# A change to a kernel

A Trainium2 kernel in Tile. Each change is traced through the code before it is run; then its result is given, and at the end why.

## The inputs

From the reference program:

~~~python
kernel_name = 'mk_prb_d1_jaxref_r4_37ef63'
_drawn_inputs = setup_inputs
def setup_inputs(seed: int=0):
    np.random.seed(seed)
    _w = jnp.asarray
    def _L0_attn_setup():
        import jax, jax.numpy as jnp
        import numpy as np
        B, S, E, H = (4, 1024, 256, 16)
        D = E // H
        def _xavier(key, out_f, in_f):
            lim = float(np.sqrt(6.0 / (in_f + out_f)))
            return jax.random.uniform(key, (out_f, in_f), jnp.float32, -lim, lim)
        def _feature_map(t):
            return jax.nn.elu(t) + 1.0
        key = jax.random.key(seed)
        ks = jax.random.split(key, 9)
        x = jax.random.normal(ks[0], (B, S, E), jnp.float32)
        Wq = _xavier(ks[1], E, E)
        Wk = _xavier(ks[2], E, E)
        Wv = _xavier(ks[3], E, E)
        Wo = _xavier(ks[4], E, E)
        bq = jnp.zeros((E,), jnp.float32)
        bk = jnp.zeros((E,), jnp.float32)
        bv = jnp.zeros((E,), jnp.float32)
        bo = jnp.zeros((E,), jnp.float32)
        return {'x': x, 'Wq': Wq, 'bq': bq, 'Wk': Wk, 'bk': bk, 'Wv': Wv, 'bv': bv, 'Wo': Wo, 'bo': bo}
    _L0_attn_in = _L0_attn_setup()
    def _L0_ffn_setup():
        import jax, jax.numpy as jnp
        import numpy as np
        N, T, D = (4, 1024, 256)
        NUM_EXPERTS = 8
        EXPERT_CAP = 2.0
        MLP_RATIO = 4
        HIDDEN = MLP_RATIO * D
        key = jax.random.key(seed)
        k1, k2, k3, k4 = jax.random.split(key, 4)
        x = jax.random.normal(k1, (N, T, D), dtype=jnp.float32)
        gate_w = jax.random.truncated_normal(k2, -2.0, 2.0, (D, NUM_EXPERTS), dtype=jnp.float32) * 0.02
        w1 = jax.random.normal(k3, (NUM_EXPERTS, D, HIDDEN), dtype=jnp.float32) * 0.02
        w2 = jax.random.normal(k4, (NUM_EXPERTS, HIDDEN, D), dtype=jnp.float32) * 0.02
        return {'x': x, 'gate_w': gate_w, 'w1': w1, 'w2': w2}
    _L0_ffn_in = _L0_ffn_setup()
    _d = {'L0_attn_x': _L0_attn_in['x'], 'L0_attn_Wq': _L0_attn_in['Wq'], 'L0_attn_bq': _L0_attn_in['bq'], 'L0_attn_Wk': _L0_attn_in['Wk'], 'L0_attn_bk': _L0_attn_in['bk'], 'L0_attn_Wv': _L0_attn_in['Wv'], 'L0_attn_bv': _L0_attn_in['bv'], 'L0_attn_Wo': _L0_attn_in['Wo'], 'L0_attn_bo': _L0_attn_in['bo'], 'L0_ffn_gate_w': _L0_ffn_in['gate_w'], 'L0_ffn_w1': _L0_ffn_in['w1'], 'L0_ffn_w2': _L0_ffn_in['w2']}
    _x0 = _d['L0_attn_x']
    _d['L0_attn_x'] = jax.random.normal(jax.random.fold_in(jax.random.key(seed), 1), (16, 1024, 256), dtype=_x0.dtype)
    del _x0
    return _d
def setup_inputs(seed=0):
    import zlib
    import numpy as np
    out = dict(_drawn_inputs(seed))
    spreads = {'L0_attn_bq': (0.0, 0.8),
     'L0_attn_bk': (0.0, 0.8),
     'L0_attn_bv': (0.0, 0.1),
     'L0_attn_bo': (0.0, 0.1)}
    factors = {'L0_attn_Wq': 7.54, 'L0_attn_Wk': 4.179}
    for name, (base, spread) in spreads.items():
        noise = np.random.default_rng([zlib.crc32(name.encode()), seed]).standard_normal(out[name].shape)
        drawn = base * np.exp(spread * noise) if base else spread * noise
        out[name] = jnp.asarray(drawn.astype(out[name].dtype))
    for name, factor in factors.items():
        out[name] = (out[name] * factor).astype(out[name].dtype)
    return out
~~~

## The kernel

This version passes the check below. Parts that the changes do not touch are left out, as marked.

~~~python
from contextlib import ExitStack
import concourse.bass as bass
import concourse.tile as tile
from concourse import mybir
from concourse.masks import make_identity
from concourse._compat import with_exitstack
F32 = mybir.dt.float32
BF16 = mybir.dt.bfloat16
U32 = mybir.dt.uint32
AF = mybir.ActivationFunctionType
ALU = mybir.AluOpType
AX = mybir.AxisListType
P = 128
LN_EPS = 1e-5
Z_EPS = 1e-6
HD = 16
CAP = 2.0
@with_exitstack
def tile_linear_attn_expert_choice_moe(
    ctx: ExitStack,
    tc: tile.TileContext,
    x: bass.AP,
# ... lines 23 to 34 left out
):
    nc = tc.nc
    B, S, E = x.shape
    NE = gate_w.shape[1]
    HID = w1.shape[2]
    NJ = S // P
    NC = E // P
    NH = HID // P
    K = int(CAP * S / NE)
    NS = K // P
    NHALF = S // 512
    G0 = 4
    G1 = G0 + (B - G0) // 2
    GROUPS = [range(0, G0), range(G0, G1), range(G1, B)]
    ROWS = [len(g) * NE for g in GROUPS]
    SPAN = [32, 64, 64]
    XR = E + NE
    ROUNDS = K // 8
    const = ctx.enter_context(tc.tile_pool(name="const", bufs=1))
    dram = ctx.enter_context(tc.tile_pool(name="dram", bufs=1, space=bass.MemoryType.DRAM))
    psum = ctx.enter_context(tc.tile_pool(name="psum", bufs=8, space=bass.MemoryType.PSUM))
    wpool = ctx.enter_context(tc.tile_pool(name="wpool", bufs=2))
    kpool = ctx.enter_context(tc.tile_pool(name="kpool", bufs=1))
    gpool = ctx.enter_context(tc.tile_pool(name="gpool", bufs=3))
    def bank(name):
        return psum.tile([P, 512], F32, tag="bank", name=name)
    xg = [dram.tile([S, XR], F32, tag=f"xg{b}", name=f"xg{b}") for b in range(B)]
    acc = [dram.tile([S, E], F32, tag=f"acc{b}", name=f"acc{b}") for b in range(B)]
    xa = [dram.tile([S, E], F32, tag=f"xa{b}", name=f"xa{b}") for b in range(B)]
    ident = const.tile([P, P], F32, name="ident")
    make_identity(nc, ident)
    mask = const.tile([P, P // HD, HD], F32, name="mask")
    nc.gpsimd.memset(mask, 1.0)
    nc.gpsimd.affine_select(
        out=mask, in_=mask, compare_op=ALU.is_ge, fill=0.0, base=0,
        pattern=[[-HD, P // HD], [0, HD]], channel_multiplier=1,
    )
    nc.gpsimd.affine_select(
        out=mask, in_=mask, compare_op=ALU.is_ge, fill=0.0, base=HD - 1,
        pattern=[[HD, P // HD], [0, HD]], channel_multiplier=-1,
    )
    maskf = mask.rearrange("p a b -> p (a b)")
    ones = const.tile([P, P], F32, name="ones")
    nc.gpsimd.memset(ones, 1.0)
    mhalf = const.tile([P, NJ], F32, name="mhalf")
    nc.gpsimd.memset(mhalf, -0.5)
    KG = E + NE
    wq_sb = const.tile([P, NC, E], F32, name="wq_sb")
    wkg_sb = const.tile([P, NC, KG], F32, name="wkg_sb")
    wv_sb = const.tile([P, NC, E], F32, name="wv_sb")
    wo_sb = const.tile([P, NC, E], F32, name="wo_sb")
    bqc = const.tile([P, NC], F32, name="bqc")
    bq_sb = const.tile([P, E], F32, name="bq_sb")
    bk_sb = const.tile([P, KG], F32, name="bk_sb")
    bv_sb = const.tile([P, NC], F32, name="bv_sb")
    bo_sb = const.tile([P, E], F32, name="bo_sb")
    def load_first_weights():
        nc.scalar.dma_start(wkg_sb[:, :, 0:E], wkT.rearrange("(c p) o -> p c o", p=P))
        nc.scalar.dma_start(wkg_sb[:, :, E:KG], gate_w.rearrange("(c p) e -> p c e", p=P))
        nc.gpsimd.memset(bk_sb[:, E:KG], 0.0)
        nc.scalar.dma_start(bk_sb[:, 0:E], bk.partition_broadcast(P))
    def load_other_weights():
        nc.sync.dma_start(wq_sb, wqT.rearrange("(c p) o -> p c o", p=P))
        nc.sync.dma_start(bqc, bq)
        nc.sync.dma_start(wv_sb, wvT.rearrange("(c p) o -> p c o", p=P))
        nc.sync.dma_start(wo_sb, woT.rearrange("(c p) o -> p c o", p=P))
        nc.sync.dma_start(bv_sb, bv.rearrange("(c p) -> p c", p=P))
        nc.sync.dma_start(bo_sb, bo.partition_broadcast(P))
    def add_one():
        nc.gpsimd.tensor_scalar(bk_sb[:, 0:E], bk_sb[:, 0:E], 1.0, None, ALU.add)
    def spread_bq(diag):
        for c in range(NC):
            nc.vector.tensor_scalar(diag[:, c, :], ident, bqc[:, c : c + 1], None, ALU.mult)
        pb = bank("pb")
        nc.tensor.matmul(
            pb[:, 0:E], ones, diag.rearrange("p c f -> p (c f)"), start=True, stop=True
        )
        nc.vector.tensor_scalar(bq_sb, pb[:, 0:E], 1.0, None, ALU.add)
    def load_w1(g, e):
        w1_sb = wpool.tile([P, NC, HID], F32, tag="w1", name=f"w1_{g}_{e}")
        wq4 = w1[e].rearrange("(q c i) f -> q i c f", q=4, c=NC)
        for q in range(4):
            nc.sync.dma_start(w1_sb[32 * q : 32 * q + 32, :, :], wq4[q])
        return w1_sb
    def load_w2(pool, g, e):
        halves = []
        for i in range(2):
            half = pool.tile([P, NH // 2, E], F32, tag=f"w2{i}", name=f"w2{i}_{g}_{e}", bufs=1)
            nc.sync.dma_start(
                half, w2[e].rearrange("(i c p) d -> i p c d", i=2, p=P)[i]
            )
            halves.append(half)
        return halves
    HALF = S // 2
    probs = [
        kpool.tile([P, NJ // 2, 2, SPAN[h]], F32, tag=f"probs{h}", name=f"probs{h}")
        for h in range(3)
    ]
    for h in range(3):
        if SPAN[h] > ROWS[h]:
            nc.gpsimd.memset(probs[h][:, :, :, ROWS[h] :], 0.0)
    idxT = [
        kpool.tile([P, NS, ROWS[h]], U32, tag=f"idxT{h}", name=f"idxT{h}") for h in range(3)
    ]
    def row_of(b):
        h = next(h for h in range(3) if b in GROUPS[h])
        return h, (b - GROUPS[h].start) * NE
    def topk(h):
        r0, at, m = ROWS[h], SPAN[h], 2 * SPAN[h]
        buf = kpool.tile([P, HALF + 2 * K], F32, tag="cur", name=f"cur{h}")
        cur = buf[0:m, 0:HALF]
# ... lines 146 to 153 left out
        idx = kpool.tile([m, K], U32, tag="idx", name=f"idx{h}")
        top = kpool.tile([m, K], F32, tag="top", name=f"top{h}")
# ... lines 156 to 167 left out
        idf = kpool.tile([m, K], F32, tag="idf", name=f"idf{h}")
        nc.vector.tensor_copy(idf, idx)
        bv, bi = buf[0:r0, HALF : HALF + K], buf[0:r0, HALF + K : HALF + 2 * K]
        nc.vector.tensor_copy(bv, top[at : at + r0, ::-1])
        nc.vector.tensor_scalar(bi, idf[at : at + r0, ::-1], float(HALF), None, ALU.add)
        yield
        first = idf[0:r0, :]
        nc.vector.tensor_tensor(bv, top[0:r0, :], bv, ALU.is_ge)
        nc.vector.tensor_tensor(first, first, bi, ALU.subtract)
        yield
        nc.vector.tensor_tensor(first, first, bv, ALU.mult)
        nc.vector.tensor_tensor(first, first, bi, ALU.add)
        yield
        pi = bank(f"pi{h}")
# ... lines 182 to 190 left out
    def advance(gen, n):
        for _ in range(n):
            if gen is not None:
                next(gen, None)
    def index(e, b0, q):
        b = b0 + q // NS
        h, r0 = row_of(b)
        return b, idxT[h][:, q % NS, r0 + e : r0 + e + 1]
    NQ = 2 * NS
    def gather(h, e, b0):
        rows = gpool.tile([P, NQ, XR], F32, tag="rows", name=f"rows{e}_{b0}")
        for q in range(NQ):
            b, ix = index(e, b0, q)
            nc.gpsimd.indirect_dma_start(
                out=rows[:, q, :], out_offset=None, in_=xg[b],
                in_offset=bass.IndirectOffsetOnAxis(ap=ix, axis=0),
            )
        return rows
    def attention(xpool, apool, tpool, zpool, first_units):
        zero = zpool.tile([P, 2 * E], F32, name="zero")
        nc.gpsimd.memset(zero, 0.0)
        class Batch:
            def __init__(self, b):
                self.b = b
        def load_x(t):
            t.x = [
                xpool.tile([P, NJ // 2, E], F32, tag="x", name=f"x{t.b}_{g}", bufs=4)
                for g in range(2)
            ]
            for g in range(2):
                nc.sync.dma_start(
                    t.x[g],
                    x[t.b].rearrange("(j p) d -> p j d", p=P)[:, 4 * g : 4 * g + 4, :],
                )
        def new_stats(t):
            t.st = tpool.tile([P, NJ, 6], F32, tag="st", name=f"st{t.b}")
            t.mv = tpool.tile([P, NJ, 2], F32, tag="mv", name=f"mv{t.b}")
            t.var = tpool.tile([P, NJ], F32, tag="var", name=f"var{t.b}")
            t.rstd = tpool.tile([P, NJ], F32, tag="rstd", name=f"rstd{t.b}")
            t.nm = tpool.tile([P, NJ], F32, tag="nm", name=f"nm{t.b}")
        def moments(t, j):
            nc.vector.bn_stats(out=t.st[:, j, :], in_=t.x[j // 4][:, j % 4, :])
        def deviations(t, js):
            for j in range(js.start, js.stop):
                nc.vector.bn_aggr(out=t.mv[:, j, :], in_=t.st[:, j, :])
            nc.vector.tensor_scalar(t.nm[:, js], t.mv[:, js, 0], -1.0, None, ALU.mult)
            nc.gpsimd.tensor_scalar(t.var[:, js], t.mv[:, js, 1], LN_EPS, None, ALU.add)
            nc.gpsimd.tensor_tensor(t.rstd[:, js], t.var[:, js], mhalf[:, js], ALU.pow)
            nc.gpsimd.tensor_tensor(t.nm[:, js], t.nm[:, js], t.rstd[:, js], ALU.mult)
        def new_xn(t):
            t.xn = xpool.tile([P, NJ, XR], F32, tag="xn", name=f"xn{t.b}", bufs=3)
        def normalize(t, js, shared=False):
            for j in range(js.start, js.stop):
                row, xrow = t.xn[:, j, 0:E], t.x[j // 4][:, j % 4, :]
                if shared and j % 2:
# ... lines 246 to 248 left out
                    )
                else:
                    nc.scalar.activation(
                        row, xrow, AF.Identity,
                        scale=t.rstd[:, j : j + 1], bias=t.nm[:, j : j + 1],
                    )
        def transpose_x(t, g):
            if g == 0:
                t.xnT = xpool.tile([P, NC, S], F32, tag="xnT", name=f"xnT{t.b}")
            for c in range(NC):
                pt = bank(f"xt{t.b}_{g}_{c}")
                for j in range(4):
                    nc.tensor.transpose(
                        pt[:, j * P : (j + 1) * P],
                        t.xn[:, 4 * g + j, c * P : (c + 1) * P],
                        ident,
                    )
                nc.scalar.copy(t.xnT[:, c, g * 512 : (g + 1) * 512], pt)
        def key(t, j):
            if j == 0:
                t.kk = xpool.tile([P, NJ, KG], F32, tag="kk", name=f"kk{t.b}")
            pk = bank(f"pk{t.b}_{j}")
            for d in range(NC):
                nc.tensor.matmul(
                    pk[:, 0:KG], t.xnT[:, d, j * P : (j + 1) * P], wkg_sb[:, d, :],
                    start=(d == 0), stop=(d == NC - 1),
                )
            nc.vector.tensor_tensor(t.kk[:, j, :], pk[:, 0:KG], bk_sb, ALU.add)
        def exp_of(t, name, g, of):
            e = tpool.tile([P, 4, E], F32, tag="e", name=f"{name}e{t.b}_{g}", bufs=3)
            nc.scalar.activation(e, of, AF.Relu, bias=1.0, scale=-1.0)
            nc.scalar.activation(e, e, AF.Exp, scale=-1.0)
            return e
        def elu(of, e):
            nc.vector.tensor_tensor(of, of, e, ALU.max)
        def khalf(t, g):
            return t.kk[:, 4 * g : 4 * g + 4, 0:E]
        def gate_exp(t):
            lg = t.kk[:, :, E:KG]
            t.mx = tpool.tile([P, NJ], F32, tag="mx", name=f"mx{t.b}")
            nc.vector.tensor_reduce(t.mx, lg, AX.X, ALU.max)
            t.ex = tpool.tile([P, NJ, NE], F32, tag="ex", name=f"ex{t.b}")
            nc.vector.tensor_tensor(
                t.ex, lg, t.mx.unsqueeze(2).to_broadcast([P, NJ, NE]), ALU.subtract
            )
            nc.scalar.activation(t.ex, t.ex, AF.Exp)
        def gate(t):
            sm = tpool.tile([P, NJ], F32, tag="sm", name=f"sm{t.b}")
            nc.vector.tensor_reduce(sm, t.ex, AX.X, ALU.add)
            rs = tpool.tile([P, NJ], F32, tag="rs", name=f"rs{t.b}")
# ... lines 299 to 306 left out
            )
            nc.sync.dma_start(xg[t.b].rearrange("(j p) d -> p j d", p=P), t.xn)
        def key_sum(t):
            s4 = tpool.tile([P, 4, E], F32, tag="s4", name=f"s4{t.b}", bufs=1)
            nc.gpsimd.tensor_tensor(s4, t.kk[:, 0:4, 0:E], t.kk[:, 4:8, 0:E], ALU.add)
            nc.gpsimd.tensor_tensor(s4[:, 0:2, :], s4[:, 0:2, :], s4[:, 2:4, :], ALU.add)
            nc.gpsimd.tensor_tensor(s4[:, 0, :], s4[:, 0, :], s4[:, 1, :], ALU.add)
            t.s4 = s4
        def key_sum_all(t):
            ps = bank(f"ps{t.b}")
            nc.tensor.matmul(ps[:, 0:E], ones, t.s4[:, 0, :], start=True, stop=True)
            t.ks = apool.tile([P, E], F32, tag="ks", name=f"ks{t.b}", bufs=2)
            nc.scalar.copy(t.ks, ps[:, 0:E])
        def query(t, g, i):
            if g == 0 and i == 0:
                t.q = [
                    apool.tile([P, 4, E], F32, tag="q", name=f"q{t.b}_{k}", bufs=4)
# ... lines 324 to 339 left out
        def query_keys(t, g):
            qk = tpool.tile([P, 4, E], F32, tag="qk", name=f"qk{t.b}_{g}")
            nc.gpsimd.tensor_tensor(
                qk, t.q[g], t.ks.unsqueeze(1).to_broadcast([P, 4, E]), ALU.mult
            )
            return qk
        def divide(t, g, qk):
            den = tpool.tile([P, 4 * E // HD], F32, tag="den", name=f"den{t.b}_{g}")
            nc.vector.tensor_reduce(
                den, qk.rearrange("p j (h f) -> p (j h) f", f=HD), AX.X, ALU.add
            )
            nc.vector.tensor_scalar(den, den, Z_EPS, None, ALU.add)
            nc.vector.reciprocal(den, den)
            qv = t.q[g].rearrange("p j (h f) -> p (j h) f", f=HD)
            nc.gpsimd.tensor_tensor(
                qv, qv, den.unsqueeze(2).to_broadcast([P, 4 * E // HD, HD]), ALU.mult
            )
        def folded_k(t, c):
            if c == 0:
                t.pg = bank(f"pg{t.b}")
            for j in range(NJ):
                nc.tensor.matmul(
                    t.pg[:, c * E : (c + 1) * E],
                    t.xn[:, j, c * P : (c + 1) * P], t.kk[:, j, 0:E],
                    start=(j == 0), stop=(j == NJ - 1),
                )
            if c == NC - 1:
                t.gt = apool.tile([P, NC, E], F32, tag="gt", name=f"gt{t.b}", bufs=2)
                nc.scalar.copy(t.gt, t.pg.rearrange("p (c d) -> p c d", c=NC))
        def folded_v(t):
# ... lines 370 to 377 left out
            t.kv = apool.tile([P, NC, P], F32, tag="kv", name=f"kv{t.b}", bufs=2)
# ... lines 379 to 387 left out
        def folded_o(t):
            pm = bank(f"pm{t.b}")
            for c in range(NC):
                nc.tensor.matmul(
                    pm[:, c * E : (c + 1) * E], t.kv[:, c, :], wo_sb[:, c, :],
                    start=True, stop=True,
                )
            t.mo = apool.tile([P, NC, E], F32, tag="mo", name=f"mo{t.b}", bufs=2)
            nc.scalar.copy(t.mo, pm.rearrange("p (c d) -> p c d", c=NC))
        def transpose_q(t, g):
            qT = apool.tile([P, NC, 4 * P], F32, tag="qT", name=f"qT{t.b}_{g}", bufs=2)
            for c in range(NC):
                pt = bank(f"qt{t.b}_{g}_{c}")
                for j in range(4):
                    nc.tensor.transpose(
                        pt[:, j * P : (j + 1) * P], t.q[g][:, j, c * P : (c + 1) * P], ident
                    )
                nc.scalar.copy(qT[:, c, :], pt)
            return qT
        def load_residual(t, g):
            if t.b < B - 2:
                xr = apool.tile([P, 4, E], F32, tag="xr", name=f"xr{t.b}_{g}", bufs=2)
            else:
                xr = xpool.tile([P, NJ // 2, E], F32, tag="x", name=f"xr{t.b}_{g}", bufs=4)
            nc.sync.dma_start(
                xr, x[t.b].rearrange("(j p) d -> p j d", p=P)[:, 4 * g : 4 * g + 4, :]
            )
            return xr
# ... lines 416 to 429 left out
        def store_attended(t, g, xr):
            queue = nc.gpsimd if t.b >= B - 2 else nc.sync
            queue.dma_start(
                xa[t.b].rearrange("(j p) d -> p j d", p=P)[:, 4 * g : 4 * g + 4, :], xr
            )
        def clear(t):
            nc.sync.dma_start(
                acc[t.b].rearrange("(p a j) d -> p a (j d)", p=P, j=2),
                zero.unsqueeze(1).to_broadcast([P, NJ // 2, 2 * E]),
            )
        ts = [Batch(b) for b in range(B)]
        every = slice(0, NJ)
        halves = [slice(0, NJ // 2), slice(NJ // 2, NJ)]
        gens, first = {}, {}
        def step(b):
            prev = ts[b - 1] if b > 0 else None
            here = ts[b] if 0 <= b < B else None
            next_ = ts[b + 1] if b + 1 < B else None
            ahead = ts[b + 2] if b + 2 < B else None
            early = b == -1
            def top(n):
                if b >= G0 - 1:
                    advance(gens.get(0), n)
            if b + 3 < B:
                load_x(ts[b + 3])
            elif b + 3 == B:
                first["w1"] = load_w1(*first_units[0][0:2])
                first["w2"] = load_w2(wpool, *first_units[0][0:2])
            if 0 <= b - 1 < B - 2:
                prev.xr = {0: load_residual(prev, 0)}
# ... lines 460 to 486 left out
            if early:
                spread_bq(
                    tpool.tile([P, 4, E], F32, tag="qk", name="diag")[:, 0, :].rearrange(
# ... lines 490 to 502 left out
            if b == B - 1:
                advance(gens[0], 3 * ROUNDS + 4)
                first["rows"] = [gather(*u) for u in first_units]
            if here:
                query(here, 0, 1)
# ... lines 508 to 549 left out
            if b == G0 - 2:
                gens[0] = topk(0)
                next(gens[0])
        load_x(ts[0])
        load_first_weights()
        load_x(ts[1])
        load_other_weights()
        for t in ts[0:2]:
# ... lines 558 to 573 left out
        for b in range(-1, B + 1):
            step(b)
        return first, gens[1]
    ET = mybir.EngineType
    every_engine = {ET.PE, ET.DVE, ET.Activation, ET.Pool, ET.SP}
    units = [(h, e, b) for h in range(3) for e in range(NE) for b in GROUPS[h][::2]]
    with ExitStack() as actx:
        xpool = actx.enter_context(tc.tile_pool(name="xpool", bufs=2))
        apool = actx.enter_context(tc.tile_pool(name="apool", bufs=1))
        tpool = actx.enter_context(tc.tile_pool(name="tpool", bufs=2))
        zpool = actx.enter_context(tc.tile_pool(name="zpool", bufs=1))
        with tc.manual_schedule(engines=every_engine):
            first, second = attention(xpool, apool, tpool, zpool, units[0:2])
    with ExitStack() as fctx:
        fpool = fctx.enter_context(
            tc.tile_pool(name="fpool", bufs=1, reuse_waits="tile")
        )
        spool = fctx.enter_context(tc.tile_pool(name="spool", bufs=1, reuse_waits="tile"))
        hpool = fctx.enter_context(tc.tile_pool(name="hpool", bufs=2, reuse_waits="tile"))
        def quadrants(h, e, b0, rows):
            rq = hpool.tile([P, NQ, 4, E // 4], F32, tag="rq", name=f"rq{e}_{b0}")
            for a in range(4):
                for q in range(4):
                    nc.sync.dma_start(
                        rq[32 * q : 32 * q + 32, :, a, :],
                        rows[32 * a : 32 * a + 32, :, q * (E // 4) : (q + 1) * (E // 4)],
                    )
            return rq
        def transposed(h, e, b0, rq):
            xT = hpool.tile([P, NC, NQ * P], F32, tag="xT", name=f"xT{e}_{b0}")
            for c in range(NC):
                nc.vector.transpose(
                    xT[:, c, :].rearrange("p (s i) -> p s i", i=32),
                    rq.rearrange("p s a d -> p (s a) d")[:, :, 32 * c : 32 * c + 32],
                )
            return xT
        HF, HT = HID // 2, NQ * P // 2
        def weight_sums(h, e, w1_sb):
            a11, a12 = w1_sb[:, 0, 0:HF], w1_sb[:, 1, 0:HF]
            a21, a22 = w1_sb[:, 0, HF:HID], w1_sb[:, 1, HF:HID]
            ws = spool.tile([P, 4, HF], F32, tag="ws", name=f"ws{h}_{e}", bufs=2)
            s1, s2, s3, s4 = (ws[:, i, :] for i in range(4))
            todo = [
                (s1, a21, a22, ALU.add), (s2, s1, a11, ALU.subtract),
                (s3, a11, a21, ALU.subtract), (s4, a12, s2, ALU.subtract),
            ]
            return ws, [lambda t=t: nc.gpsimd.tensor_tensor(*t) for t in todo]
        def token_sums(h, e, b0, xT):
            b11, b12 = xT[:, 0, 0:HT], xT[:, 0, HT : 2 * HT]
            b21, b22 = xT[:, 1, 0:HT], xT[:, 1, HT : 2 * HT]
            ts = hpool.tile([P, 4, HT], F32, tag="ts", name=f"ts{e}_{b0}")
            t1, t2, t3, t4 = (ts[:, i, :] for i in range(4))
            nc.vector.tensor_tensor(t1, b12, b11, ALU.subtract)
            nc.vector.tensor_tensor(t2, b22, t1, ALU.subtract)
            nc.vector.tensor_tensor(t3, b22, b12, ALU.subtract)
            nc.vector.tensor_tensor(t4, b21, t2, ALU.subtract)
            return ts
        ND, EH = NH // 2, E // 2
        def out_weights(w2_sb):
            return [(w[:, :, 0:EH], w[:, :, EH:E]) for w in w2_sb]
        def out_weight_sums(h, e, w2_sb):
            (b11, b12), (b21, b22) = out_weights(w2_sb)
            wt = spool.tile([P, 4, ND, EH], F32, tag="wt", name=f"wt{h}_{e}", bufs=2)
            t1, t2, t3, t4 = (wt[:, i, :, :] for i in range(4))
            todo = [
                (t1, b12, b11, ALU.subtract), (t2, b22, t1, ALU.subtract),
                (t3, b22, b12, ALU.subtract), (t4, b21, t2, ALU.subtract),
            ]
            return wt, [lambda t=t: nc.gpsimd.tensor_tensor(*t) for t in todo]
        def both(t):
            return t.rearrange("p (j t) -> p j t", j=2)
        def gelu(out, in_):
            nc.scalar.activation(out, in_, AF.Gelu_apprx_tanh)
        class Unit:
            def __init__(self, h, e, b0):
                self.h, self.e, self.b0 = h, e, b0
                self.hT = hpool.tile([P, NH, NQ * P], F32, tag="hT", name=f"hT{e}_{b0}", bufs=1)
                self.sums = hpool.tile(
                    [P, 2, ND, HT], F32, tag="sums", name=f"sums{e}_{b0}", bufs=1
                )
            def block(self, i, t, r):
                f = i * ND + 2 * r
                return self.hT[:, f : f + 2, t * HT : (t + 1) * HT]
            def half_sum(self, k, r):
                return self.sums[:, k, 2 * r : 2 * r + 2, :]
            def temp(self, tag, r):
                return hpool.tile([P, 2, HT], F32, tag=tag, name=f"{tag}{self.e}_{self.b0}_{r}")
        def layer1(u, xT, ts, w1_sb, ws, pending, between, slot):
            def product(bk, r, w, x, start):
                for j in range(2):
                    f = 2 * r + j
                    nc.tensor.matmul(
                        bk[:, j * HT : (j + 1) * HT], w[:, f * P : (f + 1) * P], x,
                        start=start and j == 0, stop=True, skip_group_check=True,
                    )
            b11, b21, b22 = xT[:, 0, 0:HT], xT[:, 1, 0:HT], xT[:, 1, HT : 2 * HT]
            a11, a12, a22 = w1_sb[:, 0, 0:HF], w1_sb[:, 1, 0:HF], w1_sb[:, 1, HF:HID]
            s1, s2, s3, s4 = (ws[:, i, :] for i in range(4))
            t1, t2, t3, t4 = (ts[:, i, :] for i in range(4))
            kept = []
            for r in range(NH // 4):
# ... lines 675 to 678 left out
                if r:
                    gelu(c22, c22)
                product(pb, r, s2, t2, True)
                if not r:
                    slot("s1")
                u2 = u.temp("u2", r)
                nc.vector.tensor_tensor(u2, both(pb), p1, ALU.add)
                product(pc, r, s1, t1, True)
                if pending:
                    pending.pop()(between)
                product(pa, r, a12, b21, False)
                gelu(u.block(0, 0, r), both(pa))
                slot(f"s{2 + r}")
                product(pb, r, s3, t3, False)
                u3 = u.temp("u3", r)
                nc.vector.tensor_tensor(u3, both(pb), p1, ALU.add)
                c22 = u.block(1, 1, r)
                nc.vector.tensor_tensor(c22, both(pc), u3, ALU.add)
                kept.append((pb, pc, p1, u2))
            gelu(c22, c22)
            for r, (pb, pc, p1, u2) in enumerate(kept):
                product(pc, r, s4, b22, False)
                c12 = u.block(0, 1, r)
                nc.vector.tensor_tensor(c12, both(pc), u2, ALU.add)
                gelu(c12, c12)
                if r:
                    first_sum(u, 0)
                product(pb, r, a22, t4, False)
                c21 = u.block(1, 0, r)
                nc.vector.tensor_tensor(c21, both(pb), p1, ALU.add)
                gelu(c21, c21)
        def first_sum(u, r):
            nc.vector.tensor_tensor(
                u.half_sum(0, r), u.block(0, 1, r), u.block(1, 1, r), ALU.add
            )
        def second_sum(u, r):
            nc.vector.tensor_tensor(
                u.half_sum(1, r), u.half_sum(0, r), u.block(0, 0, r), ALU.subtract
            )
        def third_sum(u, r):
            nc.vector.tensor_tensor(
                u.block(0, 1, r), u.block(0, 0, r), u.block(0, 1, r), ALU.subtract
            )
        def fourth_sum(u, r):
            nc.gpsimd.tensor_tensor(
                u.half_sum(0, r), u.block(1, 0, r), u.half_sum(1, r), ALU.subtract
            )
        def layer2(u, rows, w2_sb, wt, lay_out_next, slot, more_sums):
            (b11, _), (b21, b22) = out_weights(w2_sb)
            t1, t2, t3, t4 = (wt[:, i, :, :] for i in range(4))
            def hidden(i, t):
                return u.hT[:, i * ND : (i + 1) * ND, t * HT : (t + 1) * HT]
            def product(bk, a, b, start=True):
                for k in range(NS):
                    for c in range(ND):
                        nc.tensor.matmul(
                            bk[:, k * EH : (k + 1) * EH], a[:, c, k * P : (k + 1) * P],
                            b[:, c, :], start=start and k == 0 and c == 0, stop=True,
                            skip_group_check=True,
                        )
            def two(bk):
                return bk[:, 0:E].rearrange("p (k d) -> p k d", k=NS)
            def new(k):
                return bank(f"q{k}{u.e}_{u.b0}")
            def temp(tag):
                return u.temp(tag, "y")[:, 0, :].rearrange("p (k d) -> p k d", k=NS)
            def weigh(y, t, k, cols, in_):
                q = t * NS + k
                nc.scalar.activation(
                    y[:, k, cols], in_, AF.Copy, scale=rows[:, q, E + u.e : E + u.e + 1]
                )
            def scatter(y, t, k):
                b, ix = index(u.e, u.b0, t * NS + k)
                nc.gpsimd.indirect_dma_start(
                    out=acc[b], out_offset=bass.IndirectOffsetOnAxis(ap=ix, axis=0),
                    in_=y[:, k, :], in_offset=None, compute_op=ALU.add,
                )
            y0, y1 = (
                hpool.tile([P, NS, E], F32, tag="y", name=f"y{t}{u.e}_{u.b0}", bufs=4)
                for t in range(2)
            )
            px, pw = new("x"), new("w")
            product(px, hidden(0, 0), b11)
            p1 = temp("p1")
            nc.scalar.copy(p1, two(px))
            first_sum(u, 1)
            product(pw, hidden(1, 1), t4)
            for r in range(2):
                second_sum(u, r)
            pz = new("z")
            product(pz, u.sums[:, 0, :, :], t1)
            for r in range(2):
                third_sum(u, r)
                fourth_sum(u, r)
            lay_out_next()
            py = new("y")
            product(py, u.sums[:, 1, :, :], t2)
            u2 = temp("u2")
            nc.vector.tensor_tensor(u2, two(py), p1, ALU.add)
            pv = new("v")
            product(pv, hidden(0, 1), t3)
            u3 = temp("u3")
            nc.vector.tensor_tensor(u3, two(pv), u2, ALU.add)
            nc.vector.tensor_tensor(y1[:, :, EH:E], two(pz), u3, ALU.add)
            nc.vector.tensor_tensor(y1[:, :, 0:EH], two(pw), u3, ALU.add)
            for k in range(NS):
                weigh(y1, 1, k, slice(0, E), y1[:, k, :])
            scatter(y1, 1, 0)
            if more_sums:
                more_sums()
                scatter(y1, 1, 1)
            product(px, hidden(1, 0), b21, False)
            for k in range(NS):
                weigh(y0, 0, k, slice(0, EH), px[:, k * EH : (k + 1) * EH])
            slot("s4")
            product(pz, u.sums[:, 0, :, :], b22, False)
            nc.vector.tensor_tensor(y0[:, :, EH:E], two(pz), u2, ALU.add)
            def rest(between):
                for k in range(NS):
                    weigh(y0, 0, k, slice(EH, E), y0[:, k, EH:E])
                scatter(y0, 0, 0)
                if not more_sums:
                    scatter(y1, 1, 1)
                between()
                scatter(y0, 0, 1)
            return rest
        QT = 4
        NU, LAST = len(units), 4 * QT
        class Finish:
            def __init__(self):
                self.todo = [
                    (b, slice(j, j + 2))
                    for h, e, b0 in units if e == NE - 1
                    for b in (b0 + 1, b0) for j in range(0, NJ, 2)
                ]
                self.x, self.a, self.s = {}, {}, {}
            def part(self, t, p):
                b, j = self.todo[p]
                return t[b].rearrange("(p j) d -> p j d", p=P)[:, j, :]
            def load_x(self, p):
                self.x[p] = fpool.tile([P, 2, E], F32, tag="fx", name=f"fx{p}", bufs=8)
                nc.sync.dma_start(self.x[p], self.part(xa, p))
            def load_a(self, p):
                self.a[p] = hpool.tile([P, 2, E], F32, tag="fa", name=f"fa{p}", bufs=8)
                nc.sync.dma_start(self.a[p], self.part(acc, p))
            def parts_of(self, tiles, n):
                return [
                    t.rearrange("p a b -> p (a b)")[:, 2 * E * k : 2 * E * (k + 1)]
                    .rearrange("p (j d) -> p j d", d=E)
                    for t in tiles for k in range(n)
                ]
            def load_last_x(self):
                def tile(pool, tag, shape, bufs):
                    return pool.tile(shape, F32, tag=tag, name=f"fx_{tag}", bufs=bufs)
                four, two = [P, 4, 2 * E], [P, 4, E]
                parts = self.parts_of([tile(spool, "wt", four, 2)], 4)
                parts += self.parts_of([tile(wpool, f"w2{k}", two, 1) for k in range(2)], 2)
                parts += self.parts_of(
                    [tile(wpool, "w1", four, 2), tile(spool, "ws", four, 2)], 4
                )
                for p, t in enumerate(parts, len(self.todo) - LAST):
                    self.x[p] = t
                    nc.sync.dma_start(t, self.part(xa, p))
            def load_last_a(self):
                tiles = [
                    hpool.tile([P, 4, E], F32, tag=tag, name=f"fa_{tag}{k}")
                    for k, tag in enumerate(("rq", "rq", "xT", "ts"))
                ]
                for p, t in enumerate(self.parts_of(tiles, 2), len(self.todo) - 2 * QT):
                    self.a[p] = t
                    nc.sync.dma_start(t, self.part(acc, p))
            def cast(self, p):
                self.s[p] = hpool.tile([P, 2, E], BF16, tag="fb", name=f"fb{p}", bufs=5)
                nc.scalar.copy(self.s[p], self.a[p])
            def bias(self, p, engine=nc.vector):
                t = self.x[p]
                engine.tensor_tensor(
                    t, t, bo_sb.unsqueeze(1).to_broadcast([P, 2, E]), ALU.add
                )
            def add(self, p):
                nc.vector.tensor_tensor(self.x[p], self.x[p], self.s[p], ALU.add)
                nc.sync.dma_start(self.part(out, p), self.x[p])
        def plan():
            done, at = Finish(), {}
            def put(n, place, step, *args):
                at.setdefault((n, place), []).append(lambda: step(*args))
            of = [[p for p, (b, _) in enumerate(done.todo) if b in g] for g in GROUPS]
            ends = [max(n for n, u in enumerate(units) if u[0] == h) + 2 for h in range(3)]
            for k, p in enumerate(of[0]):
                n = ends[0] + k
                put(n - 1, "first", done.load_x, p)
                put(n - 1, "first", done.load_a, p)
                put(n, "s2", done.cast, p)
                put(n, "s2", done.bias, p)
                put(n, "s3", done.add, p)
            for k, p in enumerate(of[1]):
                n = ends[1] + k // 2
                put(n - 1, "first", done.load_x, p)
                put(n - 1, "first", done.load_a, p)
                put(n, "s2", done.cast, p)
                put(n, "s1" if k % 2 == 0 else "s2", done.bias, p)
                put(n, "s3" if k % 2 == 0 else "s4", done.add, p)
            first, second, third = (of[2][i * 2 * QT : (i + 1) * 2 * QT] for i in range(3))
            assert len(of[2]) == 6 * QT
            for k, p in enumerate(first):
                put(NU - 5, "first", done.load_x, p)
                put(NU - 4, f"s{1 + k // 2}", done.bias, p)
                put(NU - 2, "middle", done.load_a, p)
                put(NU - 1, ("s1", "s2", "s3", "lay")[k // 2], done.cast, p)
            put(NU - 3, "first", done.load_last_x)
            for k, p in enumerate(second):
                put(NU - 2, f"s{1 + k // 2}", done.bias, p)
                put(NU - 1, "middle", done.load_a, p)
            for k, p in enumerate(third):
                put(NU - 2 + k // 4, "gpsimd", done.bias, p, nc.gpsimd)
            places = ["s2", "s2", "s3", "s3", "lay", "lay", "lay", "lay"]
            for p, place in zip(first, places):
                put(NU - 1, place, done.add, p)
            return at, done, second, third
        def run(gen, first):
            sets = list(dict.fromkeys((h, e) for h, e, _ in units))
            w1s, w2s = {0: first["w1"]}, {0: first["w2"]}
            wss, wts = {}, {}
            rows = dict(enumerate(first["rows"]))
            def sums_of(i):
                wts[i], more = out_weight_sums(*sets[i], w2s[i])
                wss[i], todo = weight_sums(*sets[i], w1s[i])
                return todo + more
            sums = sums_of(0)
            for s in sums:
                s()
            sums = []
            def add_sums(n):
                for _ in range(n):
                    if sums:
                        sums.pop(0)()
            rq = {n: quadrants(*units[n], rows[n]) for n in range(2)}
            xT = transposed(*units[0], rq.pop(0))
            ts = token_sums(*units[0], xT)
            pending, gens = [], [gen]
            at, done, nearly, last = plan()
            rounds = [
                {"s1": 2, "s2": 2, "s3": 2, "s4": 2}, {"s1": 2, "s2": 1, "s3": 1, "s4": 2}, {}
            ]
            for n, (h, e, b0) in enumerate(units):
                i = sets.index((h, e))
                begins = not n or units[n - 1][0:2] != (h, e)
                final = n + 1 == NU
                def slot(place):
                    for step in at.pop((n, place), []):
                        step()
                    advance(gens[-1], rounds[h].get(place, 0))
                if begins and i + 1 < len(sets):
                    w1s[i + 1] = load_w1(*sets[i + 1])
                    if n:
                        w2s[i + 1] = load_w2(fpool if i % 2 == 0 else wpool, *sets[i + 1])
                def between():
                    add_sums(2)
                    if n + 2 < NU:
                        rows[n + 2] = gather(*units[n + 2])
                    slot("gpsimd")
                if not n:
                    between()
                if n and units[n - 1][0] == 0 and h == 1:
                    gens.append(topk(2))
                slot("first")
                u = Unit(h, e, b0)
                layer1(u, xT, ts, w1s[i], wss[i], pending, between, slot)
                if n + 2 < NU:
                    rq[n + 2] = quadrants(*units[n + 2], rows[n + 2])
                if not n:
                    w2s[1] = load_w2(fpool, *sets[1])
                slot("middle")
                if begins and i + 1 < len(sets):
                    sums += sums_of(i + 1)
                following = {}
                def lay_out_next():
                    if final:
                        slot("lay")
                        for p in nearly[0:QT]:
                            done.cast(p)
                    else:
                        following["xT"] = transposed(*units[n + 1], rq.pop(n + 1))
                        following["ts"] = token_sums(*units[n + 1], following["xT"])
                pending.append(
                    layer2(
                        u, rows[n], w2s[i], wts[i], lay_out_next, slot,
                        None if final else lambda: add_sums(2),
                    )
                )
                del rows[n]
                if not final:
                    xT, ts = following["xT"], following["ts"]
            pending.pop()(lambda: None)
            done.load_last_a()
            for k, p in enumerate(nearly):
                if k >= QT:
                    done.cast(p)
                done.add(p)
            for p in last:
                done.cast(p)
                done.add(p)
            assert not at
        with tc.manual_schedule(engines=every_engine):
            run(second, first)
def kernel(
    L0_attn_x, L0_attn_Wq, L0_attn_bq, L0_attn_Wk, L0_attn_bk, L0_attn_Wv, L0_attn_bv,
    L0_attn_Wo, L0_attn_bo, L0_ffn_gate_w, L0_ffn_w1, L0_ffn_w2,
):
    import numpy as _np
    import concourse.bacc as _bacc
    import concourse.tile as _tile
    from concourse import mybir as _mybir
    from concourse.bass_utils import run_bass_kernel_spmd as _run
    laid = {
        "x": L0_attn_x,
        "wqT": _np.asarray(L0_attn_Wq).T,
        "bq": _np.asarray(L0_attn_bq).reshape(-1, P).T,
        "wkT": _np.asarray(L0_attn_Wk).T,
        "bk": L0_attn_bk,
        "wvT": _np.asarray(L0_attn_Wv).T,
        "bv": L0_attn_bv,
        "woT": _np.asarray(L0_attn_Wo).T,
        "bo": L0_attn_bo,
        "gate_w": L0_ffn_gate_w,
        "w1": L0_ffn_w1,
        "w2": L0_ffn_w2,
    }
    nc = _bacc.Bacc("TRN2", target_bir_lowering=False, num_devices=1)
    arrays, args = {}, []
    for name, v in laid.items():
        a = _np.ascontiguousarray(v)
        arrays[f"in_{name}_dram"] = a
        args.append(
            nc.dram_tensor(
                f"in_{name}_dram", a.shape, _mybir.dt.from_np(a.dtype), kind="ExternalInput"
            ).ap()
        )
    shape = arrays["in_x_dram"].shape
    args.append(nc.dram_tensor("out_dram", shape, _mybir.dt.float32, kind="ExternalOutput").ap())
    with _tile.TileContext(nc) as tc:
        tile_linear_attn_expert_choice_moe(tc, *args)
    r = _run(nc, [arrays], core_ids=[0])
    return r.results[0]["out_dram"]
~~~

## The check

Each version is built for the chip and then run in the instruction-level simulator with its race detector on. The run must end, and the outputs must be finite and agree with the reference within bounds. A version can fail by a data race, a semaphore race, a deadlock, NaN or inf, wrong values, a read of memory that it has not written, or a refusal by the build. The simulator fills memory that was never written with NaN and refuses most reads of bytes that still belong to an earlier tile. Tile gives a tile its slot at its first write; tiles of one tag take their slots in the order in which the code first writes them, while other ready work may be reordered; a deadlock over slots is found when the kernel is built.

## Change 1, to the kernel above

~~~diff
--- before.py
+++ after.py
@@ -850,50 +850,54 @@
             def cast(self, p):
                 self.s[p] = hpool.tile([P, 2, E], BF16, tag="fb", name=f"fb{p}", bufs=5)
                 nc.scalar.copy(self.s[p], self.a[p])
-            def bias(self, p, engine=nc.vector):
+            def bias(self, p):
                 t = self.x[p]
-                engine.tensor_tensor(
+                nc.vector.tensor_tensor(
                     t, t, bo_sb.unsqueeze(1).to_broadcast([P, 2, E]), ALU.add
                 )
             def add(self, p):
                 nc.vector.tensor_tensor(self.x[p], self.x[p], self.s[p], ALU.add)
-                nc.sync.dma_start(self.part(out, p), self.x[p])
+            def store(self, ps):
+                for p in ps:
+                    nc.sync.dma_start(self.part(out, p), self.x[p])
         def plan():
             done, at = Finish(), {}
             def put(n, place, step, *args):
                 at.setdefault((n, place), []).append(lambda: step(*args))
             of = [[p for p, (b, _) in enumerate(done.todo) if b in g] for g in GROUPS]
             ends = [max(n for n, u in enumerate(units) if u[0] == h) + 2 for h in range(3)]
-            for k, p in enumerate(of[0]):
-                n = ends[0] + k
+            for k, p in enumerate(of[0] + of[1]):
+                n, place = ends[0] + k, "s2"
+                if k >= len(of[0]):
+                    k -= len(of[0])
+                    n = ends[1] + k
+                    if n > NU - 7:
+                        n, place = n - (NU - 6) + ends[1] + 2, "s4"
                 put(n - 1, "first", done.load_x, p)
                 put(n - 1, "first", done.load_a, p)
-                put(n, "s2", done.cast, p)
-                put(n, "s2", done.bias, p)
-                put(n, "s3", done.add, p)
-            for k, p in enumerate(of[1]):
-                n = ends[1] + k // 2
-                put(n - 1, "first", done.load_x, p)
-                put(n - 1, "first", done.load_a, p)
-                put(n, "s2", done.cast, p)
-                put(n, "s1" if k % 2 == 0 else "s2", done.bias, p)
-                put(n, "s3" if k % 2 == 0 else "s4", done.add, p)
+                put(n - 1, "s4", done.cast, p)
+                put(n, place, done.bias, p)
+                put(n, place, done.add, p)
+                put(n, place, done.store, [p])
             first, second, third = (of[2][i * 2 * QT : (i + 1) * 2 * QT] for i in range(3))
             assert len(of[2]) == 6 * QT
             for k, p in enumerate(first):
-                put(NU - 5, "first", done.load_x, p)
-                put(NU - 4, f"s{1 + k // 2}", done.bias, p)
+                put(NU - 6, "first", done.load_x, p)
+                put(NU - 5 + k // 4, "s2" if k % 4 < 2 else "s4", done.bias, p)
                 put(NU - 2, "middle", done.load_a, p)
                 put(NU - 1, ("s1", "s2", "s3", "lay")[k // 2], done.cast, p)
             put(NU - 3, "first", done.load_last_x)
-            for k, p in enumerate(second):
-                put(NU - 2, f"s{1 + k // 2}", done.bias, p)
+            for p in second:
                 put(NU - 1, "middle", done.load_a, p)
-            for k, p in enumerate(third):
-                put(NU - 2 + k // 4, "gpsimd", done.bias, p, nc.gpsimd)
-            places = ["s2", "s2", "s3", "s3", "lay", "lay", "lay", "lay"]
-            for p, place in zip(first, places):
+            places = [(NU - 3, "s4")] * 3 + [
+                (NU - 2, place) for place in ("s1", "s1", "s2", "s2", "s3", "s4", "s4")
+            ] + [(NU - 1, "s1")] + [(NU, "end")] * 5
+            for p, (n, place) in zip(second + third, places):
+                put(n, place, done.bias, p)
+            for k, p in enumerate(first):
+                place = "s2" if k < 2 else "s3" if k < 4 else "lay"
                 put(NU - 1, place, done.add, p)
+                put(NU - 1, place, done.store, [p])
             return at, done, second, third
         def run(gen, first):
             sets = list(dict.fromkeys((h, e) for h, e, _ in units))
@@ -918,7 +922,7 @@
             pending, gens = [], [gen]
             at, done, nearly, last = plan()
             rounds = [
-                {"s1": 2, "s2": 2, "s3": 2, "s4": 2}, {"s1": 2, "s2": 1, "s3": 1, "s4": 2}, {}
+                {"s1": 2, "s2": 2, "s3": 2, "s4": 2}, {"s1": 2, "s3": 2, "s4": 2}, {}
             ]
             for n, (h, e, b0) in enumerate(units):
                 i = sets.index((h, e))
@@ -936,7 +940,6 @@
                     add_sums(2)
                     if n + 2 < NU:
                         rows[n + 2] = gather(*units[n + 2])
-                    slot("gpsimd")
                 if not n:
                     between()
                 if n and units[n - 1][0] == 0 and h == 1:
@@ -970,14 +973,18 @@
                 if not final:
                     xT, ts = following["xT"], following["ts"]
             pending.pop()(lambda: None)
-            done.load_last_a()
             for k, p in enumerate(nearly):
                 if k >= QT:
                     done.cast(p)
                 done.add(p)
+                done.store([p])
+            for step in at.pop((NU, "end")):
+                step()
+            done.load_last_a()
             for p in last:
                 done.cast(p)
                 done.add(p)
+                done.store([p])
             assert not at
         with tc.manual_schedule(engines=every_engine):
             run(second, first)
~~~

### Trace

**1. The diff, in order.**
- `bias` loses its `engine` argument; all bias adds run on VectorE over `self.x[p]` and `bo_sb`.
- `add` loses its store; a new `store(ps)` DMAs `self.x[p]` to `out`.
- `plan`, groups 0 and 1: one loop, one part per unit, some folded back to slot "s4"; tags `fx`, `fa`, `fb`.
- `plan`, group 2: `first` loads at NU-6, with biases at NU-5 and NU-4. `second` and `third` biases follow a new `places` list, five of them at `(NU, "end")`. Stores are listed after adds.
- `rounds[1]`: {s1 2, s2 1, s3 1, s4 2} becomes {s1 2, s3 2, s4 2}.
- `between` loses `slot("gpsimd")`.
- Tail: explicit stores, the "end" steps, and `load_last_a` moved after the `nearly` loop.

**2. Constants.** K = 256, NS = 2, NQ = 4, G1 = 10, and groups hold 4, 6 and 6 batches. Units number 16 + 24 + 24, so NU = 64, with `ends` = [17, 41, 65]. Each batch gives four parts, hence 64 parts: of[0] is 0..15, of[1] is 16..39, of[2] is 40..63. Then `first` = 40..47, `second` = 48..55, `third` = 56..63. The assertion 24 == 6 * QT holds.

**3. Groups 0 and 1 by hand.** For k = 0, n = 17: load_x and load_a at (16, first), cast at (16, s4), bias, add and store at (17, s2). For k = 15, n = 32. For of[1], k = 0 gives n = 41 and k = 16 gives n = 57, still s2. At k = 17, n = 58 > 57, so n = 58 - 58 + 43 = 43 in s4; k = 23 gives n = 49. So part 33 loads at (42, first), casts at (42, s4) and finishes at (43, s4). Every part runs load, cast, bias, add, store in program order.

**4. Does a load of `acc` now precede a scatter into it?** Unit n's `rest` is emitted inside layer1 of n+1, after that unit's `slot("first")`. Part 0 is batch 1 (unit 14, whose `rest` came in unit 15) and loads at 16, as before. Batch 2, fed by unit 15, starts with part 12 at 28. For of[1], part 16 is batch 5 (unit 37) and loads at 40. The folded parts 33..35 are batch 9, whose y1 scatters sit in unit 39's layer2; they load at 42..44. Parts 36..39 are batch 8, whose last scatter comes in unit 40; they load at 45..48. No load is early.

**5. `fx`, eight slots.** In units 42..48 the "first" slot loads at most two parts, each stored one unit later, so about four are live. Part 32 loads at 56 and is stored at (57, s2). The eight loads of `first` at (58, first) therefore find every older user's store already written in the code. No later `fx` tile exists; the last parts use other tags.

**6. `fb`, five slots.** At (42, s4) parts 18 and 33 are cast. At 43, s2 adds 18. The (43, s4) list is in put order: cast 19, then bias, add and store of 33, then cast 34. At most three are live there. In unit 63, casts go s1: 40, 41; s2: 42, 43, then adds 40, 41; s3: 44, 45, then adds 42, 43; lay: 46, 47, then adds 44..47, then casts 48..51. Cast 45 needs a slot freed by add 40, already issued; casts 48..51 need adds 43..46. These close in program order.

**7. `fa`, eight slots: can the sync queue block a needed instruction?** `second` loads eight at (63, middle), when six of the `first` casts have been emitted; casts 46 and 47 come in "lay". So two loads on sync wait for ScalarE work further on in the code. Do those casts need sync? Parts 46 and 47 were loaded at (62, middle), ahead on that queue, and their `fb` slots come from adds 41 and 42, already issued on VectorE. The waiting loads clear. Stores of 44..47 sit behind them, and no cast or "lay" add depends on those stores. For groups 0 and 1 the cast now comes in the unit of its load, four or fewer live.

**8. The `places` list.** It has 3 + 7 + 1 + 5 = 16 entries against 16 parts, so the zip drops none. `load_last_x` yields 4 + 4 + 4 + 4 = 16 parts, 48..63, at (61, first); the earliest bias on them is (61, s4). Parts 48..55 take indices 0..7, ending at (62, s3), before the `nearly` adds. Parts 56, 57 go to (62, s4), 58 to (63, s1), 59..63 to "end". The "end" loop precedes the `last` adds, so each part gets its bias once, before its add. `first` is biased at 59 and 60 after its load at 58, and added at 63.

**9. Leftover steps.** Slot names used are first, s1 to s4, middle, lay and end. s1, s2 and s3 are called in layer1 (r = 0, 1), s4 in layer2, and "lay" under `final`. Nothing is put under "gpsimd" any more, so removing its call strands nothing. `at.pop((NU, "end"))` has a key. `assert not at` holds.

**10. Dropped stores.** `add` is called for groups 0 and 1, `first`, `nearly` and `last`. Each of those five places now has a `store`. All 64 parts are written.

**11. `load_last_a` later.** It writes parts 56..63 into two `rq`, one `xT` and one `ts` tile. Their casts come in the loop right after it. The earlier holders were read by transposes and matmuls already issued. It follows `pending.pop()`, so batches 14 and 15 are fully scattered first. The `nearly` parts use `load_a` tiles, so none reads `self.a[56..63]` early.

**12. `rounds`.** Total stays six per unit; only the third step moves, from s2 to s3. Units 16..37 give 132 steps, plus two at s1 of 38, before the gather for unit 40, the same as before. `topk` is partly left out, yet it drains in about 3 * 32 + 4 = 100 steps by the `advance` in `step`. If its bank `pi` lands in s3, layer1 holds two `pb`, two `pc` and a `pa` being drained: six of eight banks.

**13. Engine legality.** The bias is an fp32 add on SBUF tiles with a broadcast `bo_sb`, the form VectorE already executed. The Trainium skill warns that DVE program order alone does not make a same-engine read-after-write safe; bias followed by add on one tile is such a pair, and both are tracked tile accesses inside the Tile context, which emits the waits.

**14. Weighing.** No fault was found. The riskiest new access is the folded group 1 traffic in units 42..49, closed by the (n-1) load and cast against the (n, s4) add. The `fa` wait in unit 63 closes on adds already issued. The forecast is a pass.

Verdict before the run: it passes the check (chance of passing: 94 in 100).

### Result

The version passed the check. It also gave the right result on a Trainium2 chip.

## Why change 1 passed

A near version deadlocked:

~~~text
DeadlockException: Deadlock detected!
Tile fx47_17104 (needed by I-17105, InstDMACopy from kernel.py::820) is waiting for a slot of tag 'fx' of pool 'fpool' (bufs=8); all of that tag's slots are held by fx33_16872, fx40_17090, fx41_17092, fx42_17094, fx43_17096, fx44_17098, fx45_17100, fx46_17102.
If the tiles on a line above must be live at the same time, raise bufs= for their tag or give some of them another tag.
  line 1026, in kernel: with _tile.TileContext(nc) as tc:
~~~

From that version to this one:

~~~diff
--- before.py
+++ after.py
@@ -872,6 +872,6 @@
                     k -= len(of[0])
                     n = ends[1] + k
-                    if n > NU - 6:
-                        n, place = n - (NU - 5) + ends[1] + 2, "s4"
+                    if n > NU - 7:
+                        n, place = n - (NU - 6) + ends[1] + 2, "s4"
                 put(n - 1, "first", done.load_x, p)
                 put(n - 1, "first", done.load_a, p)
~~~

The narrowest place is tag `fx` of `fpool`, `bufs=8`, at `put(NU - 6, "first", done.load_x, p)`: with NU = 64, parts 40 to 47 are all first written in the "first" slot of unit 58 and need all eight slots. Every older part must have its `store` earlier in the code. `if n > NU - 7:` ensures that: part 33 (k = 17, n = 58) is folded to n = 43, with its load at 42 and its store in (43, "s4"). The last unfolded part is 32, n = 57, stored in (57, "s2").

The near version tested `n > NU - 6`, that is 58 > 58, which is false. Part 33 then loaded in (57, "first") and was stored only in (58, "s2"), behind the eight loads. The message names this: `fx47_17104` waits while `fx33_16872` and `fx40` to `fx46` hold all eight slots. The slot of `fx33` could only come free after its bias, add and store, and that store is also issued by `nc.sync`, after the load of `fx47`. The cycle is likely through that order; the message names the holders, not the cycle. The deciding rule, that a tile takes a free slot of its tag at its first write, comes from the message and the check's statement. The version with `NU - 7` also gave the right result on the chip.

The trace in hindsight. Step 5 decided it, with the fold worked out in step 3: part 32 is the last unfolded part, stored at (57, s2) before the eight loads at (58, first). Step 10 counts "five places" by taking groups 0 and 1 separately; the new code has four `add` sites (the merged loop, `first`, `nearly`, `last`), each with a store, so its conclusion stands. Step 14 named the traffic in units 42..49 as the riskiest, whereas the near run broke at unit 58. Step 12 rested on left-out lines for the length of `topk` and for the banks of `layer1`; the pass settles both for this version.

To carry over. When stores or loads of a pooled tag are moved between slots of a schedule, check at each burst that fills all `bufs` that every older tile's last reader is written before the burst, or else neither stands behind the waiting loads on their queue nor depends on work behind them (as with the casts in step 7), testing the threshold at its boundary value.
